# A change to a kernel

A Trainium2 kernel in raw Bass. Each change is traced through the code before it is run; then its result is given, and at the end why.

## The inputs

From the reference program:

~~~python
kernel_name = 'mk_gnn_preln_d2_gnn_r8_310ea3'
~~~

The reference program's inputs, by name, type and shape:

~~~text
x: float32 [6250, 64]
src: int32 [206250]
dst: int32 [206250]
L0_gnn_W1: float32 [64, 128]
L0_gnn_b1: float32 [128]
L0_gnn_W2: float32 [128, 128]
L0_gnn_b2: float32 [128]
L0_gnn_W3: float32 [128, 128]
L0_gnn_b3: float32 [128]
L0_gnn_W4: float32 [128, 64]
L0_gnn_b4: float32 [64]
L1_gnn_WM1: float32 [64, 128]
L1_gnn_bM1: float32 [128]
L1_gnn_WM2: float32 [128, 128]
L1_gnn_bM2: float32 [128]
L1_gnn_WM3: float32 [128, 64]
L1_gnn_bM3: float32 [64]
L1_gnn_WU1: float32 [128, 128]
L1_gnn_bU1: float32 [128]
L1_gnn_WU2: float32 [128, 128]
L1_gnn_bU2: float32 [128]
L1_gnn_WU3: float32 [128, 64]
L1_gnn_bU3: float32 [64]
~~~

## The kernel

This version passes the check below. Parts that the changes do not touch are left out, as marked.

~~~python
from contextlib import ExitStack
import numpy as np
import concourse.bass as bass
from concourse import mybir
ACT = mybir.ActivationFunctionType
ALU = mybir.AluOpType
AX = mybir.AxisListType
F32 = mybir.dt.float32
F16 = mybir.dt.float16
BF16 = mybir.dt.bfloat16
FP8 = mybir.dt.float8e4
I32 = mybir.dt.int32
U16 = mybir.dt.uint16
U8 = mybir.dt.uint8
N = 6250
E = 206250
NB = 49
TAIL = N - 128 * 48
EP, EC = 125, 1650
RUN = 110
NPV = EC // RUN
NG = 25
SLOT = 64
NT = 13
TILE_BYTES = NB * 512
EPS = 1e-5
HIGH_NIBBLES = -0x0F0F0F10
ORDER1 = list(range(13))
ORDER2 = [11, 10, 9, 12] + list(range(9))
ORDER3 = [8, 7, 6, 5, 4, 3, 2, 1, 0, 9, 10, 11, 12]
def tile_groups(t):
    return [24] if t == 12 else [2 * t, 2 * t + 1]
def tile_windows(t):
    return 53 if t == 12 else 256
def tile_blocks(t):
    return [(48, 0, TAIL)] if t == 12 else [(4 * t + j, 128 * j, 128) for j in range(4)]
def group_pairs(g):
    return 53 if g == 24 else 128
# ... lines 39 to 53 left out
    def __init__(self, sem):
        self.sem = sem
        self.n = 0
        self.items = []
        self.seen = {}
    def wait(self, *tokens):
        for tok in tokens:
            if tok is None or tok[1] == 0:
                continue
            sem, v = tok
            if self.seen.get(id(sem), 0) < v:
                self.seen[id(sem)] = v
                self.items.append((None, sem, v))
    def do(self, f, *tokens, inc=True):
        self.wait(*tokens)
        if inc:
            self.n += 1
        self.items.append((f, self.sem if inc else None, 1))
        return (self.sem, self.n)
    def dma(self, f, line, *tokens):
        self.wait(*tokens)
        line.n += 16
        self.items.append((f, line.sem, 16))
        return (line.sem, line.n)
    def play(self, e):
        for f, sem, v in self.items:
            if f is None:
                e.wait_ge(sem, v)
            elif sem is None:
                f(e)
            else:
                f(e).then_inc(sem, v)
class Line:
    def __init__(self, sem):
        self.sem = sem
        self.n = 0
def general_path(nc, sem, at, d, ps, ID):
    NBLK, ROWS = NB * 128, NB * 128 + 128
    internal = lambda name, f, rows=NBLK: nc.dram_tensor(name, (rows, f), F32, kind="Internal").ap()
# ... lines 93 to 96 left out
    def new(name, shape, dt=F32):
        o = cur[0]
        cur[0] += (int(np.prod(shape[1:])) * mybir.dt.size(dt) + 31) // 32 * 32
        return at("g_" + name, o, shape, dt)
    SI = new("src", [EP, EC], I32)
    DI = new("dst", [EP, EC], I32)
    DF = new("dstf", [EP, EC])
    ZERO = new("zero", [128, 50 * 128])
    W = {}
# ... lines 106 to 108 left out
    ROW = {n: new("r" + n, [128, f]) for n, f in (("b2", 128), ("b4", 64), ("bM3", 64), ("bU3", 64))}
    COL = {n: new("c" + n, [128, 1]) for n in ("b1", "b3", "bM1", "bM2", "bU1", "bU2")}
    LT = new("lower", [128, 128])
    DUMP = new("dump", [128, 1])
    IT = new("it", [128, 129], I32)
    SC = new("sc", [128, 1], I32)
    DC = new("dc", [128, 1])
    DB = new("db", [128, 128])
    EQ = new("eq", [128, 128])
    EL = new("el", [128, 128])
    ND = new("nd", [128, 4])
    TI = new("ti", [128, 1], I32)
    GV = new("gv", [128, 128])
    CV = new("cv", [128, 128])
# ... lines 123 to 127 left out
    SM = new("sm", [128, 16])
# ... lines 129 to 131 left out
    before = [None]
# ... lines 133 to 151 left out
        before[0] = (sems[key], count * total[key] + int(count > 1))
# ... lines 153 to 160 left out
            def body(i):
                for k in mine:
                    eng, f, inc, key, _ = lines[k]
                    if k > 0:
                        pk, done = lines[k - 1][3], lines[k - 1][4]
                        e.wait_ge(sems[pk], i * total[pk] + (done + first[pk]))
                        if eng == "gpsimd" and inc == 16:
                            e.sem_inc(aside)
                    elif count > 1:
                        e.wait_ge(sems[lk], i * total[lk] + 1)
                    f(e, i).then_inc(sems[key], inc)
# ... lines 172 to 221 left out
    def layer(o, w, v, b, f=128):
        return [te(lambda e, i: e.matmul(ps[0:128, 0, 0:128], w, v, start=True, stop=True)),
                ac(lambda e, i: e.activation(o, ps[0:128, 0, 0:128], ACT.Relu, bias=b))]
    def last_layer(o, w, v, row, f):
        return [te(lambda e, i: e.matmul(ps[:, 1, 0:f], v, w, start=True, stop=True)),
                ve(lambda e, i: e.tensor_tensor(o, ps[:, 1, 0:f], row, op=ALU.add))]
    def turn(o, v, f):
        return [te(lambda e, i: e.matmul(ps[0:f, 2, 0:128], v, ID[:, :], start=True, stop=True)),
                ac(lambda e, i: e.activation(o, ps[0:f, 2, 0:128], ACT.Copy))]
# ... lines 231 to 285 left out
def build_gnn(nc, x, src, dst, W1, b1, W2, b2, W3, b3, W4, b4,
              WM1, bM1, WM2, bM2, WM3, bM3, WU1, bU1, WU2, bU2, WU3, bU3, out, dbg=None):
    ctx = ExitStack()
    sem = lambda name: ctx.enter_context(nc.semaphore(name))
    bc = lambda ap, shape: ap.to_broadcast(shape)
    top = [16512]
    def region(nbytes):
        at = top[0]
        top[0] += (nbytes + 31) // 32 * 32
        assert top[0] <= 229344, top[0]
        return at
    def at(name, offset, shape, dt):
        return nc.alloc_sbuf_tensor_at(name, shape, dt, offset=offset)
    def new(name, shape, dt):
        size = int(np.prod(shape[1:])) * mybir.dt.size(dt)
        return at(name, region(size), shape, dt)
    def area(start, size):
        cur = [start]
        def take(name, shape, dt):
            o = cur[0]
            cur[0] += (int(np.prod(shape[1:])) * mybir.dt.size(dt) + 31) // 32 * 32
            assert cur[0] <= start + size, (name, cur[0] - start, size)
            return at(name, o, shape, dt)
        return take
# ... lines 310 to 315 left out
    OHB = [at(f"ohb{i}", rOH + i * 46080, [128, 256, 32], I32) for i in range(2)]
    OHA = [at(f"oha{i}", rOH + i * 46080 + 32768, [128, 256, 13], I32) for i in range(2)]
# ... lines 318 to 320 left out
    XR = later("xr", [128, NB, 64], F32)
    def halved(name, offset, n):
        return (at(name, offset, [128, n], F32), at(name + "h", offset, [128, n], F16),
                at(name + "l", offset + 2 * n, [128, n], F16))
# ... lines 325 to 327 left out
    RHL, QHL = (later(n, [128, 2, 512], F16) for n in ("rhl", "qhl"))
    COL2 = later("cols2", [128, 52], F32)
    VT2 = later("vt2", [128, 49], F32)
    HH = later("hh", [128, 4, 128], F16)
    SC3 = {n: later(f"{n}3", [128, 128], F32) for n in ("wa", "wb", "wc", "sr", "sv")}
    SC3.update({n: later(f"{n}3", [128, 128], I32) for n in ("se", "si")})
    AV = {}
# ... lines 335 to 339 left out
    def counts(i, t):
        return AV[i, t == 12]
    def a8(i, t):
        return counts(i, t)[:].rearrange("p a w -> p (a w)").bitcast(FP8).rearrange("p (a n) -> p a n", a=NB)
    def own(i, t):
        if t == 12:
            return counts(i, t)[0:TAIL, 48, :], ID8[0:TAIL, 0:TAIL].bitcast(U16)
        flat = counts(i, t)[:].rearrange("p a w -> p (a w)")[:, 1024 * t:1024 * t + 1280]
        return (flat.rearrange("p (j x) -> p j x", x=320)[:, :, 0:64],
                bc(ID8[:, :].bitcast(U16).unsqueeze(1), [128, 4, 64]))
    def flat_tile(i, t):
        return counts(i, t)[:].rearrange("p a w -> p (a w)").bitcast(U8)
    early = area(rOH + 46080, 46080)
    DSTS = early("dsts", [EP, EC], I32)
    SRCS = early("srcs", [EP, EC], I32)
    TAB = early("tab", [EP, EC], I32)
    early = area(rA[0], TILE_BYTES)
    LOW = early("low", [EP, NPV, 256], BF16)
    GCUM = early("gcum", [EP, NPV, NG], BF16)
    GONE = early("gone", [EP, NPV, NG], BF16)
    IOT = early("iot", [128, 256], BF16)
    GIO = early("gio", [128, NG], F32)
    GII = early("gii", [128, NG], I32)
    PU = early("pu", [EP, NPV], I32)
    PG = early("pg", [EP, NPV], I32)
    PUF = early("puf", [EP, NPV], F32)
    PGF = early("pgf", [EP, NPV], F32)
    early = area(rA[1], TILE_BYTES)
    X0 = early("x0", [128, NB, 64], F32)
    HF = early("hf", [128, NB, 64], F32)
    ID = new("ident", [128, 128], F32)
    IDB = new("identb", [128, 128], BF16)
    IDH = new("identh", [128, 128], F16)
# ... lines 373 to 380 left out
    WUT, WUH, WUL = halved("wut", region(512), 128)
    WUZ, WZH, WZL = halved("wuz", region(512), 128)
# ... lines 383 to 385 left out
    COLS = new("cols", [128, 16], F32)
    DF = new("df", [128, NG, 2], F32)
    D16 = new("d16", [128, NG, 2], I32)
    IDX = new("idx", [128, NG, 2], I32)
    BASE = new("base", [128, NG, 2], F32)
    PTR = new("ptr", [128, NG, 2], I32)
    PTF = new("ptf", [128, 4], F32)
    CNT = new("cnt", [128, 4], F32)
    VAL = new("val", [128, NT], F32)
    BIA = new("bia", [128, 512], BF16)
    ONB = new("onb", [128, 128], BF16)
    ST = new("st", [128, NB, 6], F32)
    LN = new("ln", [128, 6, NB], F32)
    FLG = new("flg", [128, 8], F32)
    FLI = new("fli", [1, 1], I32)
    ONE = new("one", [128, 1], F32)
    rZ = region(3 * 2048)
    ZT, RT, VT = (at(n, rZ + 2048 * i, [128, 512], F32) for i, n in enumerate(("zt", "rt", "vt")))
    early = area(rZ, 3 * 2048)
    SC = {n: early(f"{n}1", [128, 128], F32) for n in ("wa", "wb", "wc")}
    SC.update({n: early(f"{n}1", [128, 128], I32) for n in ("se", "si")})
    SC["sr"] = early("sr1", [128, 128], F32)
    BP = [early(f"bp{i}", [128, 128], BF16) for i in range(3)]
    ZHL = at("zhl", rZ, [128, 2, 512], F16)
    UCA = new("uca", [128, 8], F32)
    early = area(rZ + 2 * 2048, 2048)
    SV = SC["sv"] = early("sv", [128, 128], F32)
    gsize = 2 * 1760 + 2 * 1024 + 4 * 1024 + 512 + 2 * 2048 + 896
    rG = region(gsize)
    gat = area(rG, gsize)
    RB = [gat(f"rb{i}", [128, 4, RUN], I32) for i in range(2)]
    REC = [gat(f"rec{i}", [128, 4, SLOT], I32) for i in range(2)]
    FL = gat("fl", [128, 256], I32)
    FP = gat("fp", [128, 256], I32)
    FX = gat("fx", [128, 256], I32)
    FB = gat("fb", [128, 256], I32)
    FK = gat("fk", [128, 256], BF16)
    TF = [gat(f"tf{i}", [128, 4, 256], BF16) for i in range(2)]
    RM = gat("rm", [128, 4, RUN], BF16)
    gat = area(rG, gsize)
    ACC = gat("acc", [128, 1568], I32)
    rQ1 = rG + 6272
    Q1 = gat("q1", [128, 512], F32)
    OT = [gat(f"ot{i}", [128, 4, 64], F32) for i in range(2)]
    HN = gat("hn", [128, 4, 64], F32)
    ZC = gat("zc", [64, 512], F32)
    ONES = gat("ones", [128, 128], F32)
    W3X, WM2X, WU2X = (gat(n, [128, 128], F16) for n in ("w3x", "wm2x", "wu2x"))
    W4X, WM3X, WU3X = (gat(n, [128, 64], F16) for n in ("w4x", "wm3x", "wu3x"))
    SRC2 = at("src2", rOH + 2 * TILE_BYTES + 768, [EP, EC], I32)
    ps = ctx.enter_context(nc.psum_tensor("ps", [128, 8, 512], F32))
    psb = lambda: ps[:, 6, :].bitcast(BF16).rearrange("p (k w) -> p k w", k=4)
    tabD = nc.dram_tensor("tabD", (E, 1), I32, kind="Internal").ap()
    AD = nc.dram_tensor("AD", (NT, 128, TILE_BYTES), U8, kind="Internal").ap()
    S = Queue(sem("sp"))
    P = Queue(sem("pool"))
    V = Queue(sem("dve"))
    A = Queue(sem("act"))
    T = Queue(sem("pe"))
    line = lambda name: Line(sem("d_" + name))
    def pool(f, *tokens):
        return P.do(f, (P.sem, P.n), *tokens)
    ld = {}
    def load(q, name, dst_ap, src_ap, *tok):
        ld[name] = q.dma(lambda e: e.dma_start(dst_ap, src_ap), line(name), *tok)
# ... lines 451 to 453 left out
    def load_x(k):
        a = slice(12 * k, 12 * k + 12)
        load(S, f"x{k}", X0[:, a, :], x[128 * a.start:128 * a.stop, :].rearrange("(a p) f -> p a f", p=128))
        if k == 3:
            load(S, "x4", X0[0:TAIL, 48, :], x[6144:N, :], t_x0z)
    load_x(0)
    load_x(1)
    CI = {n: i for i, n in enumerate(["b1", "b3", "bM1", "bM2", "bU1", "bU2"])}
    col = lambda n: COLS[:, CI[n]:CI[n] + 1]
    PHALF = COLS[:, 6:7]
    S3C = COLS[:, 7:8]
    S2C = COLS[:, 8:9]
    UC = COLS[:, 9:10]
    C520 = COLS[0:64, 10:11]
    SIXTEEN = COLS[:, 12:13]
    EXPECT = COLS[:, 13:14]
    IOTI = RT[:, 0:256].bitcast(I32)
    t_ioti = pool(lambda e: e.iota(IOTI, pattern=[[1, 256]], base=0, channel_multiplier=0))
    t_gii = pool(lambda e: e.iota(GII[:, :], pattern=[[1, NG]], base=0, channel_multiplier=0))
    t_iot = A.do(lambda e: e.activation(IOT[:, :], IOTI, ACT.Copy), t_ioti)
    t_gio = A.do(lambda e: e.activation(GIO[:, :], GII[:, :], ACT.Copy), t_gii)
    t_onb = pool(lambda e: e.memset(ONB[:, :], 1.0))
    IDI = VT[:, 0:128].bitcast(I32)
    t_idi = pool(lambda e: e.iota(IDI, pattern=[[1, 128]], base=0, channel_multiplier=-1))
    t_id = pool(lambda e: e.tensor_scalar(ID[:, :], IDI, 0.0, None, op0=ALU.is_equal), t_idi)
    t_idb = A.do(lambda e: e.activation(IDB[:, :], ID[:, :], ACT.Copy), t_id)
    t_id8 = A.do(lambda e: e.activation(ID8[:, :], ID[:, :], ACT.Copy), t_id)
    t_idh = A.do(lambda e: e.activation(IDH[:, :], ID[:, :], ACT.Copy, scale=2.0 ** -9))
    DFI = VT[:, 128:178].bitcast(I32)
    t_dfi = pool(lambda e: e.iota(DFI, pattern=[[256, NG], [1, 2]], base=0, channel_multiplier=2))
    t_df = A.do(lambda e: e.activation(DF[:].rearrange("p g r -> p (g r)"), DFI, ACT.Copy), t_dfi)
    t_d16 = pool(lambda e: e.iota(D16[:].rearrange("p g r -> p (g r)"), pattern=[[4096, NG], [16, 2]],
                                  base=0, channel_multiplier=32))
# ... lines 487 to 506 left out
    C = ps[:, 7, 0:50].rearrange("p (r g) -> p r g", r=2)
    for j in range(NPV):
        tl = V.do(lambda e, j=j: e.tensor_scalar(LOW[:, j, :], IOT[0:EP, :], PUF[:, j:j + 1], None, op0=ALU.is_gt))
        T.do(lambda e, j=j: e.matmul(C, ONB[0:EP, :], bc(GCUM[:, j, :].unsqueeze(1), [EP, 2, NG]),
                                     start=(j == 0), stop=False), tl, t_onb, inc=False)
# ... lines 512 to 518 left out
    for ch in range(2):
# ... lines 520 to 522 left out
        t_tabD.append(S.dma(lambda e, c=c: e.dma_start(tabP[:, c], TAB[:, c]), line(f"tab{ch}"), t_tab))
# ... lines 524 to 528 left out
    t_r, t_ptr, t_k, t_rm, t_fld, t_fb, t_fx, t_tr, t_tf = {}, {}, {}, {}, {}, {}, {}, {}, {}
    def gather_runs(s):
        t = ORDER1[s]
        toks = []
        for q, g in enumerate(tile_groups(t)):
            n = group_pairs(g)
            for r in range(2):
                c = 2 * q + r
                toks.append(P.dma(lambda e, c=c, g=g, r=r, n=n: e.indirect_dma_start(
                    RB[s % 2][0:n, c, :], None, dstR,
                    bass.IndirectOffsetOnAxis(ap=IDX[:].rearrange("p g r -> p (g r)")[0:n, 2 * g + r:2 * g + r + 1], axis=0)),
                    l_rb[s % 2][c], t_idx, t_rm.get(s - 2)))
        t_r[s] = toks
    def refine(s):
        t = ORDER1[s]
        gs = tile_groups(t)
        n, g0, m = group_pairs(gs[0]), gs[0], 2 * len(gs)
        flat = lambda b: b[:].rearrange("p g r -> p (g r)")[0:n, 2 * g0:2 * g0 + m]
        V.wait(*t_r[s], t_df)
        for c in range(m):
            a = t_rm[s] = V.do(lambda e, c=c: e.tensor_scalar(RM[0:n, c, :], RB[s % 2][0:n, c, :], flat(DF)[:, c:c + 1], None,
                                                              op0=ALU.is_lt, op1=ALU.add, accum_out=CNT[0:n, c:c + 1]))
        a = V.do(lambda e: e.tensor_tensor(PTF[0:n, 0:m], CNT[0:n, 0:m], flat(BASE), op=ALU.add), a, t_base)
        t_ptr[s] = V.do(lambda e: e.tensor_scalar(flat(PTR), PTF[0:n, 0:m], float(E - SLOT), None, op0=ALU.min), a)
    def gather_edges(s):
        t = ORDER1[s]
        toks = []
        for q, g in enumerate(tile_groups(t)):
            n = group_pairs(g)
            for r in range(2):
                c = 2 * q + r
                toks.append(P.dma(lambda e, c=c, g=g, r=r, n=n: e.indirect_dma_start(
                    REC[s % 2][0:n, c, :], None, tabD,
                    bass.IndirectOffsetOnAxis(ap=PTR[:].rearrange("p g r -> p (g r)")[0:n, 2 * g + r:2 * g + r + 1], axis=0)),
                    l_rec[s % 2][c], t_ptr[s], *t_tabD, t_fb.get(s - 2)))
        t_k[s] = toks
# ... lines 565 to 579 left out
    def high_digit(s):
        t = ORDER1[s]
        n, m = group_pairs(tile_groups(t)[0]), 2 * len(tile_groups(t))
        t_fld[s] = A.do(lambda e: e.activation(FK[0:n, 0:64 * m], FX[0:n, 0:64 * m], ACT.Relu, bias=SIXTEEN[0:n, :],
                                               scale=-1.0, accum_out=VAL[0:n, t:t + 1]), t_fx[s], t_tr.get(s - 1), t_cst)
    def transposes(s):
        t = ORDER1[s]
        last = None
        T.wait(t_fld[s], t_fb[s], t_tf.get(s - 1), t_idb, t_mlp_v.get("bank6"))
        fb = FB[:, :].bitcast(BF16).rearrange("p (c two) -> p c two", two=2)
        fp = FP[:, :].bitcast(BF16).rearrange("p (c two) -> p c two", two=2)
# ... lines 591 to 596 left out
        t_tr[s] = last
    t_oh, t_bld, t_ev = {}, {}, {}
    def take_fields(s):
        w = tile_windows(ORDER1[s])
        A.do(lambda e: e.activation(TF[s % 2][:, 0:2, 0:w], psb()[:, 0:2, 0:w], ACT.Copy), t_tr[s], t_oh.get(s - 2))
        yield
        t_tf[s] = t_tf["bank6"] = A.do(lambda e: e.activation(TF[s % 2][:, 2:4, 0:w], psb()[:, 2:4, 0:w], ACT.Copy,
                                                              scale=PHALF), t_cst)
# ... lines 605 to 617 left out
    def units(t):
        w = tile_windows(t)
        u = []
        for a in range(0, w, 20):
            n = min(20, w - a)
            u.append((a, [n // 2, n // 2] if n % 2 == 0 else [min(10, n), n - min(10, n)]))
        return u
# ... lines 625 to 628 left out
    def build_unit(s, u):
# ... lines 630 to 643 left out
        buf = counts(s % 2, t)
        A.wait(tok, t_c, tk.get("h1") if s else None)
        if ns[0] == ns[1]:
            n = ns[0]
# ... lines 648 to 660 left out
    def add_own(s):
        v, one = own(s % 2, ORDER1[s])
        t_own[s] = V.do(lambda e: e.tensor_tensor(v, v, one, op=ALU.add), t_ev[s], t_id8)
    l_spill = [line("spill0"), line("spill1")]
    t_spill = {}
    def spill(s):
        t = ORDER1[s]
        nb = NB * 2 * tile_windows(t)
        pieces = 4 if s + 3 < NT else 1
        for k in range(pieces):
            c = slice(nb * k // pieces, nb * (k + 1) // pieces)
            t_spill[t] = S.dma(lambda e, c=c: e.dma_start(AD[t, :, c], flat_tile(s % 2, t)[:, c]), l_spill[s % 2],
                               t_own[s], t_spill.get(t))
    def norm_stats(blocks):
        for a in blocks:
            tk["st"] = V.do(lambda e, a=a: e.bn_stats(ST[:, a, :], X0[:, a, :]), ld[f"x{a // 12}"])
# ... lines 677 to 694 left out
    def norm_apply(a, b):
        for a0 in range(a, b, 6):
            a1 = min(a0 + 6, b)
            for k in range(a0, a1):
                t_hf = A.do(lambda e, k=k: e.activation(HF[:, k, :], X0[:, k, :], ACT.Relu, bias=LN[:, 5, k:k + 1],
                                                        scale=LN[:, 4, k:k + 1]), tk["ln"])
            t_hi = A.do(lambda e, a0=a0, a1=a1: e.activation(H1[:, a0:a1, 0:64], HF[:, a0:a1, :], ACT.Copy), t_hf)
            yield
        norm_apply.high = t_hi
    def norm_low(a, b):
        tk["h1"] = pool(lambda e: e.tensor_tensor(H1[:, a:b, 64:128], HF[:, a:b, :], H1[:, a:b, 0:64],
                                                  op=ALU.subtract), norm_apply.high)
    def absolute(dst_ap, src_ap, *tok):
        return V.do(lambda e: e.tensor_scalar(dst_ap.bitcast(I32), src_ap.bitcast(I32), 0x7FFFFFFF, None,
                                              op0=ALU.bitwise_and), *tok)
# ... lines 710 to 723 left out
    def weight_steps():
        WA, WB, WC, SR = (SC[n] for n in ("wa", "wb", "wc", "sr"))
# ... lines 726 to 802 left out
    def weight_steps3():
        yield from halves("wu1", WUT, WUH, WUL, None, None, 64, 8.0, 2.0 ** -12, ld["wuh"], ld["wuhb"], ld["bU1"])
        yield from halves("wuz", WUZ, WZH, WZL, None, S3C, 64, 4160.0, 1.0, tk["s3c"], ld["wuz"], ld["wuzb"])
        yield from results("wu1", col("bU1"), "wu1", "wuz")
        yield from halves("wu2", WU2T, WU2H, WU2L, WU2X, lay["wu1"]["back"], 128, 32768.0, 1.0, ld["wu2"], ld["bU2"])
        yield from results("wu2", col("bU2"), "wu2")
        yield from halves("wu3", WU3T, WU3H, WU3L, WU3X, lay["wu2"]["back"], 128, None, 1.0, ld["wu3"])
# ... lines 810 to 862 left out
            V.do(lambda e, k=k: e.scalar_tensor_tensor(lay[k]["scale"], lay[k]["unit"], 2048.0, cs["sr"], op0=ALU.mult,
                                                       op1=ALU.mult))
# ... lines 865 to 868 left out
    t_mlp_v = {}
# ... lines 870 to 879 left out
        def one(k, i):
            tok = T.do(lambda e: e.matmul(z, H1[:, i, :], v[:, i, :], start=(k == 0), stop=(k == NB - 1)),
                       t_ev[s], t_zt.get(s - 2), tk["w2s"] if s else None, tk["h1"], t_own[s] if i in mine else None,
                       inc=(k == NB - 1))
            if k == NB - 1:
                t_agg[s] = tok
# ... lines 886 to 888 left out
    def mlp1_take(s):
        n = 2 * tile_windows(ORDER1[s])
        t_zt[s] = A.do(lambda e: e.activation(ZT[:, 0:n], ps[:, 4 + s % 2, 0:n], ACT.Copy), t_agg[s], t_mlp_v.get(("w1", s - 1)),
                        tk["w2s"])
    def mlp1_a(s):
        n = 2 * tile_windows(ORDER1[s])
        t_mlp_v["w1", s] = T.do(lambda e: e.matmul(ps[:, 6, 0:n], W1S[:, :], ZT[:, 0:n], start=True, stop=True),
                                t_zt[s], tk["w1s"], t_tf.get("bank6"), tk["w2s"])
        t_mlp_v["bank6"] = t_mlp_v["r", s] = A.do(lambda e: e.activation(RT[:, 0:n], ps[:, 6, 0:n], ACT.Relu, bias=col("b1")),
                               t_mlp_v["w1", s], t_mlp_v.get(("w2", s - 1)), ld["b1"])
    def mlp1_b(s):
        t = ORDER1[s]
        bl = tile_blocks(t)
        m, w = bl[0][2], 128 * len(bl)
        T.do(lambda e: e.matmul(ps[0:m, 7, 0:w], ONB[:, 0:m], BIA[:, 0:w], start=True, stop=False),
             t_mlp_v.get(("lo", s - 1)), tk["w2s"], t_onb, t_idx, inc=False)
        for k, (blk, c0, _) in enumerate(bl):
            tok = T.do(lambda e, c0=c0, last=(k == len(bl) - 1): e.matmul(
                ps[0:m, 7, c0:c0 + 128], RT[:, c0:c0 + m], W2S[:, :], start=False, stop=last), t_mlp_v["r", s])
        t_mlp_v["w2", s] = tok
        b0, nb = bl[0][0], len(bl)
        v3 = ps[0:m, 7, 0:w].rearrange("p (b f) -> p b f", f=128)
        t_mlp_v["hi", s] = A.do(lambda e: e.activation(H2[0:m, b0:b0 + nb, 0:128], v3, ACT.Relu), t_mlp_v["w2", s])
    def mlp1_lo(s):
        t = ORDER1[s]
        bl = tile_blocks(t)
        m, nb, b0 = bl[0][2], len(bl), bl[0][0]
        v3 = ps[0:m, 7, 0:128 * nb].rearrange("p (b f) -> p b f", f=128)
        t_h2[t] = t_mlp_v["lo", s] = V.do(lambda e: e.scalar_tensor_tensor(
            H2[0:m, b0:b0 + nb, 128:256], v3, 0.0, H2[0:m, b0:b0 + nb, 0:128],
            op0=ALU.max, op1=ALU.subtract), t_mlp_v["hi", s])
    l_a = [line(f"a{i}") for i in range(4)]
    l_ot = [line("ot0"), line("ot1")]
    t_ld, t_z2, t_or, m2, t_h3, t_h2t = {}, {}, {}, {}, {}, {}
    spans = lambda t: (tile_blocks(t)[0][0], len(tile_blocks(t)), tile_blocks(t)[0][2])
    def reload(order, i, key, *tokens):
        t = order[i]
        nb = NB * 2 * tile_windows(t)
        b = buf2(i) if key == 2 else buf3(i)
        t_ld[key, i] = S.dma(lambda e: e.dma_start(flat_tile(b, t), AD[t, :, 0:nb]), l_a[b], t_spill[t], *tokens)
    def buf2(i):
        return (i + 1) % 4
    def buf3(i):
        return buf2(12 - i % 4)
    def agg2(i):
        t = ORDER2[i]
        n = 2 * tile_windows(t)
        v = a8(buf2(i), t)
        z = ps[:, i % 2, 0:n]
        steps = []
        def one(blk, half, first, last):
            tok = T.do(lambda e: e.matmul(z, H2[:, blk, 128 * half:128 * half + 128], v[:, blk, :], start=first, stop=last),
                       t_ld.get((2, i)), m2.get(("zt", i - 2)), t_h2[12 if blk == 48 else blk // 4], t_own[L], inc=last)
            if last:
                t_z2[i] = tok
        for blk in range(NB):
            for half in range(2):
                steps.append(lambda blk=blk, half=half: one(blk, half, blk + half == 0, blk + half == NB))
        return steps
    def check_tile(i):
        t = ORDER2[i]
        flat = counts(buf2(i), t)[:].rearrange("p a w -> p (a w)")
        if t == 12:
            parts = [(ACC[:, :].bitcast(U16)[:, 0:NB * 53], flat)]
        else:
            parts = [(ACC[:, :], flat.bitcast(I32)[:, 1568 * k:1568 * k + 1568]) for k in range(4)]
        for acc, part in parts:
            yield
            t_or[i] = t_or["last"] = V.do(lambda e, acc=acc, part=part: e.tensor_tensor(acc, acc, part, op=ALU.bitwise_or),
                                          t_or["last"], t_ld.get((2, i)), t_own[L])
    def parts_of(f, high, low, *tokens):
        h = A.do(lambda e: e.activation(high, f, ACT.Copy, scale=2.0 ** -11), *tokens)
        return V.do(lambda e: e.scalar_tensor_tensor(low, high, -2048.0, f, op0=ALU.mult, op1=ALU.add), h)
    def relu_parts(m_, key, i, F, HL, bank, n, name, tok, *free):
        o = lay[name]
        r = A.do(lambda e: e.activation(F[:, 0:n], ps[:, bank, 0:n], ACT.Relu, bias=o["bias"], scale=o["scale"]),
                 tok, tk[name], *free)
        m_[key, i] = r
        return parts_of(F[:, 0:n], HL[:, 0, 0:n], HL[:, 1, 0:n], r)
    def products(bank, n, high, low, extra, HL, name, *tokens):
        T.wait(*tokens, tk[name])
        T.do(lambda e: e.matmul(ps[:, bank, 0:n], high[:, :], HL[:, 0, 0:n], start=True, stop=False), inc=False)
        T.do(lambda e: e.matmul(ps[:, bank, 0:n], low[:, :], HL[:, 0, 0:n], start=False, stop=False), inc=False)
        return T.do(lambda e: e.matmul(ps[:, bank, 0:n], extra[:, :], HL[:, 1, 0:n], start=False, stop=True))
    def node_products(bank, bl, high, low, extra, HL, name, *tokens):
        T.wait(*tokens, tk[name])
        m = bl[0][2]
        for k, (_, c0, _) in enumerate(bl):
            for j, (part, w) in enumerate(((0, high), (0, low), (1, extra))):
                last = k == len(bl) - 1 and j == 2
                tok = T.do(lambda e, k=k, c0=c0, j=j, part=part, w=w: e.matmul(
                    ps[0:m, bank, 64 * k:64 * k + 64], HL[:, part, c0:c0 + m], w[:, :], start=(j == 0), stop=(j == 2)), inc=last)
        return tok
    def chain2(i):
        t = ORDER2[i]
        n = 2 * tile_windows(t)
        b0, nb, m = spans(t)
        bl = tile_blocks(t)
        cols = slice(128 * b0, 128 * b0 + n)
        b64 = lambda bank: ps[0:m, bank, 0:64 * nb].rearrange("p (b f) -> p b f", f=64)
        z = ps[:, i % 2, 0:n]
        m2["zt", i] = A.do(lambda e: e.activation(RT[:, 0:n], z, ACT.Copy, scale=2048.0), t_z2[i], m2.get(("q2lo", i - 1)),
                           t_mlp_v["w2", NT - 1])
        zl = parts_of(RT[:, 0:n], ZHL[:, 0, 0:n], ZHL[:, 1, 0:n], m2["zt", i], m2.get(("a", i - 1)), t_mlp_v["w1", NT - 1])
        yield
        m2["a", i] = products(6, n, W3H, W3L, W3X, ZHL, "w3", zl, m2.get(("v3", i - 1)), t_mlp_v["r", NT - 1])
        lo = relu_parts(m2, "r", i, RT, RHL, 6, n, "w3", m2["a", i], m2.get(("e", i - 1)), t_mlp_v["w2", NT - 1])
        yield
        b = node_products(7, bl, W4H, W4L, W4X, RHL, "w4", lo, m2.get(("q2", i - 1)), t_mlp_v["lo", NT - 1])
        x2 = V.do(lambda e: e.scalar_tensor_tensor(XR[0:m, b0:b0 + nb, :], b64(7), lay["w4"]["unit"][0:m, :],
                                                   XR[0:m, b0:b0 + nb, :], op0=ALU.mult, op1=ALU.add), b, tk["xr"])
        for k in range(nb):
            st = V.do(lambda e, k=k: e.bn_stats(ST[0:m, b0 + k, :], XR[0:m, b0 + k, :]), x2)
        sl = slice(b0, b0 + nb)
        L = lambda j: LN[0:m, j, sl]
        V.do(lambda e: e.tensor_tensor(L(0), ST[0:m, sl, 1], ST[0:m, sl, 4], op=ALU.add), st)
# ... lines 1005 to 1016 left out
        for k in range(nb):
            h = A.do(lambda e, k=k: e.activation(HN[0:m, k, :], XR[0:m, b0 + k, :], ACT.Relu,
                                                 bias=LN[0:m, 5, b0 + k:b0 + k + 1], scale=LN[0:m, 4, b0 + k:b0 + k + 1]),
                     q, m2.get(("tr", i - 1)))
        hi = A.do(lambda e: e.activation(HH[0:m, 0:nb, 0:64], HN[0:m, 0:nb, :], ACT.Copy), h)
        lo = V.do(lambda e: e.tensor_tensor(HH[0:m, 0:nb, 64:128], HN[0:m, 0:nb, :], HH[0:m, 0:nb, 0:64],
                                            op=ALU.subtract), hi)
        yield
        for k, (blk, c0, mm) in enumerate(bl):
            m2["tr", i] = T.do(lambda e, k=k, c0=c0: e.matmul(ps[:, 5, c0:c0 + m], HH[0:m, k, :], IDH[0:m, 0:m],
                                                              start=True, stop=True), lo, m2.get(("h2t", i - 1)))
        t_h2t[t] = m2["h2t", i] = A.do(lambda e: e.activation(H2T[:, cols], ps[:, 5, 0:n], ACT.Copy, scale=512.0), m2["tr", i])
        t_xb[t] = pool(lambda e: e.tensor_tensor(XR[0:m, b0:b0 + nb, :], XR[0:m, b0:b0 + nb, :],
                                                 bc(BU3R[0:m, :].unsqueeze(1), [m, nb, 64]), op=ALU.add), h, ld["bu3"])
        yield
        T.do(lambda e: e.matmul(ps[:, 6, 0:n], WM1H[:, :], H2T[:, cols], start=True, stop=False),
             m2["h2t", i], tk["wm1"], m2["r", i], inc=False)
        c = T.do(lambda e: e.matmul(ps[:, 6, 0:n], WM1L[:, :], H2T[:, cols], start=False, stop=True))
        m2["q1lo", i] = lo = relu_parts(m2, "q1", i, Q1, QHL, 6, n, "wm1", c, m2.get(("d", i - 1)))
        yield
        d = m2["d", i] = products(7, n, WM2H, WM2L, WM2X, QHL, "wm2", lo, x2)
        m2["q2lo", i] = lo = relu_parts(m2, "q2", i, RT, RHL, 7, n, "wm2", d, b)
        yield
        m2["e", i] = node_products(6, bl, WM3H, WM3L, WM3X, RHL, "wm3", lo, m2["q1", i])
        v3 = VT[0:m, 0:64 * nb].rearrange("p (b f) -> p b f", f=64)
        m2["v3", i] = V.do(lambda e: e.scalar_tensor_tensor(v3, b64(6), 2.0 ** -3, bc(BM3R[0:m, :].unsqueeze(1), [m, nb, 64]),
                                                            op0=ALU.mult, op1=ALU.add), m2["e", i], m2.get(("lo", i - 1)))
        m2["lo", i] = parts_of(v3, H3[0:m, sl, 0:64], H3[0:m, sl, 64:128], m2["v3", i], t_h3z)
        t_h3[t] = m2["lo", i]
    m3, t_z3, t_out = {}, {}, {}
    t_apart = {}
    def take_own(i):
        t = ORDER3[i]
        v, one = own(buf3(i), t)
        t_apart[i] = V.do(lambda e: e.tensor_tensor(v, v, one, op=ALU.subtract), t_ld.get((3, i)),
                          t_z2[12 - i] if i < 4 else None, t_id8)
    def agg3(i):
        t = ORDER3[i]
# ... lines 1055 to 1057 left out
        steps = []
        order = [blk for tt in ORDER2 for blk, _, _ in tile_blocks(tt)]
        def one(k, blk):
            tok = T.do(lambda e: e.matmul(z, H3[:, blk, :], v[:, blk, :], start=(k == 0), stop=(k == NB - 1)),
                       t_ld.get((3, i)), m3.get(("zt", i - 4)), t_h3[12 if blk == 48 else blk // 4],
                       m2["zt", NT - 1 if i >= 3 else NT - 2], t_apart[i], inc=(k == NB - 1))
            if k == NB - 1:
                t_z3[i] = tok
        for k, blk in enumerate(order):
            steps.append(lambda k=k, blk=blk: one(k, blk))
        return steps
    def chain3(i):
        t = ORDER3[i]
        n = 2 * tile_windows(t)
        b0, nb, m = spans(t)
        bl = tile_blocks(t)
        cols = slice(128 * b0, 128 * b0 + n)
        T.do(lambda e: e.matmul(ps[:, 5, 0:n], WUH[:, :], H2T[:, cols], start=True, stop=False),
             t_h2t[t], tk["wu1"], m3.get(("h", i - 1)), m2["h2t", NT - 1], inc=False)
        q = T.do(lambda e: e.matmul(ps[:, 5, 0:n], WUL[:, :], H2T[:, cols], start=False, stop=True))
        m3["h", i] = A.do(lambda e: e.activation(Q1[:, 0:n], ps[:, 5, 0:n], ACT.Identity, bias=lay["wu1"]["bias"],
                                                 scale=lay["wu1"]["scale"]), q, m3.get(("qlo", i - 1)), m2["q1lo", NT - 1])
        z = ps[:, (i + 1) % 4, 0:n]
        z2 = ZHL[:].rearrange("p h n -> p (h n)")
        q = A.do(lambda e: e.activation(ZC[:, 0:n], z[64:128, :], ACT.Copy), t_z3[i],
                 m3.get(("zt", i - 1)))
        m3["zt", i] = V.do(lambda e: e.scalar_tensor_tensor(VT[0:64, 0:n], z[0:64, :], 2048.0, ZC[:, 0:n], op0=ALU.mult,
                                                            op1=ALU.add), q,
                           m3.get(("zl", i - 1)), m2["lo", NT - 1])
        m3["zl", i] = parts_of(VT[0:64, 0:n], z2[0:64, 0:n], z2[64:128, 0:n], m3["zt", i], m3.get(("a", i - 1)),
                               m2["a", NT - 1])
        yield
        T.do(lambda e: e.matmul(ps[:, 6, 0:n], WZH[:, :], z2[:, 0:n], start=True, stop=False),
             m3["zl", i], tk["wu1"], m3.get(("o", i - 1)), m2["v3", NT - 1], inc=False)
        m3["a", i] = T.do(lambda e: e.matmul(ps[:, 6, 0:n], WZL[:, :], z2[:, 0:n], start=False, stop=True))
        f = RT[:, 0:n]
        m3["r", i] = V.do(lambda e: e.scalar_tensor_tensor(f, ps[:, 6, 0:n], lay["wuz"]["scale"], Q1[:, 0:n], op0=ALU.mult,
                                                           op1=ALU.add), m3["a", i], m3["h", i], m2["q2lo", NT - 1])
        r = A.do(lambda e: e.activation(f, f, ACT.Relu), m3["r", i])
        lo = parts_of(f, RHL[:, 0, 0:n], RHL[:, 1, 0:n], r, m3.get(("b", i - 1)), m2["e", NT - 1])
        yield
        m3["b", i] = products(7, n, WU2H, WU2L, WU2X, RHL, "wu2", lo, m3.get(("q", i - 1)), m2["q2", NT - 1])
        m3["qlo", i] = lo = relu_parts(m3, "q", i, Q1, QHL, 7, n, "wu2", m3["b", i], m3.get(("c", i - 1)), m2["d", NT - 1])
        yield
        m3["c", i] = node_products(6, bl, WU3H, WU3L, WU3X, QHL, "wu3", lo, m3["r", i])
        m3["o", i] = V.do(lambda e: e.scalar_tensor_tensor(
            OT[i % 2][0:m, 0:nb, :], ps[0:m, 6, 0:64 * nb].rearrange("p (b f) -> p b f", f=64), lay["wu3"]["unit"][0:m, :],
            XR[0:m, b0:b0 + nb, :], op0=ALU.mult, op1=ALU.add), m3["c", i], t_xb[t], t_out.get(i - 2))
        rows = out[128 * b0:128 * b0 + n, :]
        t_out[i] = S.dma(lambda e: e.dma_start(rows.rearrange("(b p) f -> p b f", p=m), OT[i % 2][0:m, 0:nb, :]),
                         l_ot[i % 2], m3["o", i])
    t_xb = {}
    def take(gen, n):
        for _ in range(n):
            next(gen, None)
    gather_runs(0)
    S.wait(*t_r[0])
    load_x(2)
    load_x(3)
    load(S, "w1", W1S[0:64, :], W1)
    load(S, "w1b", W1S[64:128, :], W1)
    load(S, "w2", W2S[:, :], W2)
    for n, b in (("b1", b1), ("b3", b3), ("bM1", bM1), ("bM2", bM2), ("bU1", bU1), ("bU2", bU2)):
        load(S, n, COLS[:, CI[n]:CI[n] + 1], b.unsqueeze(1))
    load(S, "b2", B2R[:, :], bc(b2.unsqueeze(0), [128, 128]))
    load(S, "w3", W3S[:, :], W3)
    load(S, "w4", W4T[:, :], W4)
    load(S, "b4", B4R[:, :], bc(b4.unsqueeze(0), [128, 64]))
# ... lines 1126 to 1152 left out
    take(norm, 9)
    tk["w1s"] = A.do(lambda e: e.activation(W1S[:, :], W1S[:, :], ACT.Copy, scale=0.125), ld["w1"], ld["w1b"])
    weights = weight_steps()
    apply = norm_apply(24, NB)
# ... lines 1157 to 1188 left out
    L = NT - 1
    w2 = iter(())
    AT_U = {0: (7, 2, 3, 5), 1: (4, 6, 7, 9)}
    for s in range(NT):
        if s >= 1:
            add_own(s - 1)
            spill(s - 1)
        agg = agg1(s - 1) if s >= 1 else []
        nu = len(units(ORDER1[s]))
        oh = onehots(s + 1) if s + 1 < NT else iter(())
        tfs = iter(())
        done = 0
        at_u = AT_U.get(s, (2, 6, 7, 9))
        for u in range(13):
# ... lines 1203 to 1231 left out
            if s == L and u == nu:
                load(S, "xr", XR[:, 0:48, :], x[0:6144, :].rearrange("(a p) f -> p a f", p=128), t_bld[L], t_bld[L - 1])
                load(S, "xrt", XR[0:TAIL, 48, :], x[6144:N, :])
                reload(ORDER2, 1, 2)
                reload(ORDER2, 2, 2)
                load(S, "src2", SRC2[:, :], src.rearrange("(p c) -> p c", c=EC))
                load(S, "wu2", WU2T[:, :], WU2)
                load(S, "wu3", WU3T[:, :], WU3)
                load(S, "bu3", BU3R[:, :], bc(bU3.unsqueeze(0), [128, 64]))
                t_or["last"] = V.do(lambda e: e.memset(ACC[:, :], 0), t_tr[L])
                w2 = weight_steps2()
            take(w2, 4)
            for _ in range(4):
                take(oh, 1)
# ... lines 1246 to 1256 left out
    for f in agg1(L):
        f()
    t_h3z = pool(lambda e: e.memset(H3[96:128, 48, :], 0.0), t_agg[L])
    def expectation():
        a = V.do(lambda e: e.tensor_scalar(SRC2[:, :], SRC2[:, :], 9, None, op0=ALU.logical_shift_right), ld["src2"])
        yield
        tk["exp"] = A.do(lambda e: e.activation(SRC2[:, :], SRC2[:, :], ACT.Copy, accum_out=EXPECT[0:EP, :]), a, t_cst)
    def sweep(nsteps, agg, parts):
        for p in range(nsteps):
            for f in parts.get(p, ()):
                f()
            agg[p]()
    for i in range(NT):
        agg = agg2(i)
        n = len(agg)
        parts = {}
        def put(frac, f):
            parts.setdefault(min(n - 1, int(frac * n)), []).append(f)
        if i == 0:
            for k in range(n):
                parts.setdefault(k, []).append(lambda: next(w2, None))
            for j, at_n in ((L - 1, 0.02), (L, 0.2)):
                if j == L:
                    put(at_n - 0.03, lambda: mlp1_take(L))
                put(at_n, lambda j=j: mlp1_a(j))
                put(at_n + 0.08, lambda j=j: mlp1_b(j))
                put(at_n + 0.12, lambda j=j: mlp1_lo(j))
        elif ORDER2[i] == 12:
            ch = chain2(i - 1)
            for fr in (0.0, 0.5):
                put(fr, lambda ch=ch: next(ch, None))
        elif ORDER2[i - 1] == 12:
            for fr in (0.0, 0.24, 0.38, 0.43, 0.48, 0.53, 0.58):
                put(fr, lambda ch=ch: next(ch, None))
            ch2 = chain2(i - 1)
            for fr in (0.35, 0.6, 0.66, 0.82, 0.88, 0.91, 0.94, 0.97, 0.99):
                put(fr, lambda ch2=ch2: next(ch2, None))
        else:
            ch = chain2(i - 1)
            for fr in (0.0, 0.07, 0.14, 0.36, 0.52, 0.60, 0.68, 0.78, 0.90):
                put(fr, lambda ch=ch: next(ch, None))
        if i == 1:
            ex = expectation()
            put(0.48, lambda: next(ex, None))
            put(0.92, lambda: next(ex, None))
        if i == 5:
            w3 = weight_steps3()
        if i >= 5:
            for fr in (0.20, 0.22, 0.24, 0.26, 0.28, 0.30, 0.41, 0.43, 0.45, 0.47, 0.49):
                put(fr, lambda: next(w3, None))
        orc = check_tile(i)
        for fr in (0.0, 0.26, 0.40, 0.59, 0.73) if ORDER2[i - 1] == 12 else (0.0, 0.01, 0.07, 0.58, 0.68):
            put(fr, lambda orc=orc: next(orc, None))
        sweep(n, agg, parts)
        for _ in orc:
            pass
        for _ in w2:
            print("w2 left")
        if i + 4 < NT:
            reload(ORDER2, i + 4, 2, t_z2[i], t_or[i])
    def verdict():
        w = 1568
        a = t_or["last"]
        while w > 49:
            w //= 2
# ... lines 1322 to 1333 left out
        verdict.tok = V.do(lambda e: e.tensor_tensor(FLI[0:1, 0:1], ps[0:1, 4, 1:2], FLG[0:1, 2:3], op=ALU.add), a)
    for _ in w3:
        print("w3 left")
    judge = verdict()
    for i in range(NT):
        agg = agg3(i)
        parts = {}
        if i == 0:
            first = agg
            continue
        if i == 1:
            for k in range(3):
                take_own(k)
            agg = first[:-4] + agg[:-4] + first[-4:] + agg[-4:]
        n = len(agg)
        def put(frac, f):
            parts.setdefault(min(n - 1, int(frac * n)), []).append(f)
        if 1 < i < NT - 1:
            put(0.9, lambda: take_own(i + 1))
        if i == 1:
            ch = chain2(NT - 1)
            for fr in (0.0, 0.07, 0.14, 0.34, 0.50, 0.58, 0.66, 0.74, 0.82):
                put(fr, lambda ch=ch: next(ch, None))
        else:
            if i == 2:
                ch = chain3(0)
                for fr in (0.0, 0.1, 0.25, 0.4):
                    put(fr, lambda ch=ch: next(ch, None))
            ch = chain3(i - 1)
            for fr in (0.0, 0.15, 0.45, 0.7) if i > 2 else (0.45, 0.55, 0.7, 0.85):
                put(fr, lambda ch=ch: next(ch, None))
            if i > 2:
                put(0.8, lambda: next(judge, None))
        sweep(n, agg, parts)
        for k in (0, 1) if i == 1 else (i,):
            if k + 4 < NT:
                reload(ORDER3, k + 4, 3, t_z3[k], t_or["last"])
    for _ in chain3(NT - 1):
        pass
    for i in range(NT - 2, NT):
        S.wait(t_out[i])
    t_flag = verdict.tok
    S.wait(t_flag)
    if dbg is not None:
        for name, ap_fn, toks in (("H2", lambda: H2[:].rearrange("p a f -> p (a f)"), []),
# ... lines 1379 to 1386 left out
    G = general_path(nc, sem, at, dict(
# ... lines 1388 to 1390 left out
    def run(name, q, e):
        q.play(e)
        bad = e.alloc_register(f"bad_{name}")
        e.reg_load(bad, FLI[0:1, 0:1])
        with e.If_ne(bad, 0):
            G(name, e)
    with nc.Block() as block:
        @block.sync
        def _(e):
            run("sync", S, e)
        @block.gpsimd
        def _(e):
            run("gpsimd", P, e)
        @block.vector
        def _(e):
            run("vector", V, e)
        @block.scalar
        def _(e):
            run("scalar", A, e)
        @block.tensor
        def _(e):
            run("tensor", T, e)
    ctx.close()
_INS = ['x', 'src', 'dst',
# ... lines 1415 to 1417 left out
_OUTS = [((6250, 64), 'float32')]
def kernel(**inputs):
# ... lines 1420 to 1425 left out
    for name in _INS:
        a = _np.ascontiguousarray(inputs[name])
        arrays[f"in_{name}_dram"] = a
        args.append(nc.dram_tensor(f"in_{name}_dram", a.shape, _mybir.dt.from_np(a.dtype), kind="ExternalInput").ap())
    for i, (shape, dtype) in enumerate(_OUTS):
        dt = _mybir.dt.from_np(_np.dtype(dtype))
        args.append(nc.dram_tensor(f"out_{i}_dram", shape, dt, kind="ExternalOutput").ap())
# ... lines 1433 to 1437 left out
~~~

## The check

Each version is built for the chip and then run in the instruction-level simulator with its race detector on. The run must end, and the outputs must be finite and agree with the reference within bounds. A version can fail by a data race, a semaphore race, a deadlock, NaN or inf, wrong values, a read of memory that it has not written, or a refusal by the build. The simulator fills memory that was never written with NaN and refuses most reads of bytes that still belong to an earlier tile. The race detector takes semaphore waits and drains, with what follows from them, as order. Queue order serves between TensorE's matmuls and transposes, except in the row-tile case below; on another engine it does not order a compute instruction's write after an earlier compute instruction's read, whatever the distance. It also counts as data races, when nothing orders them, two engines on one PSUM bank and 32-partition quadrant, reads included; two matmuls from different row tiles of one tiling mode into one bank and quadrant; and two Pool instructions in which different Q7 cores both read or both write the same 16 partitions, the cores being counted from each operand's start partition. A wait on an engine's compute instruction covers its earlier compute instructions. Most reads of SBUF or PSUM bytes last written under another tensor's name are refused, padding included.

## Change 1, to the kernel above

~~~diff
--- before.py
+++ after.py
@@ -1266,15 +1266,18 @@
             for f in parts.get(p, ()):
                 f()
             agg[p]()
+    def put(frac, f):
+        parts.setdefault(min(n - 1, int(frac * n)), []).append(f)
+    def spread(gen, *fracs):
+        for fr in fracs:
+            put(fr, lambda: next(gen, None))
+        return gen
     for i in range(NT):
         agg = agg2(i)
         n = len(agg)
         parts = {}
-        def put(frac, f):
-            parts.setdefault(min(n - 1, int(frac * n)), []).append(f)
         if i == 0:
-            for k in range(n):
-                parts.setdefault(k, []).append(lambda: next(w2, None))
+            spread(w2, *(k / n for k in range(n)))
             for j, at_n in ((L - 1, 0.02), (L, 0.2)):
                 if j == L:
                     put(at_n - 0.03, lambda: mlp1_take(L))
@@ -1282,31 +1285,20 @@
                 put(at_n + 0.08, lambda j=j: mlp1_b(j))
                 put(at_n + 0.12, lambda j=j: mlp1_lo(j))
         elif ORDER2[i] == 12:
-            ch = chain2(i - 1)
-            for fr in (0.0, 0.5):
-                put(fr, lambda ch=ch: next(ch, None))
+            ch = spread(chain2(i - 1), 0.0, 0.5)
         elif ORDER2[i - 1] == 12:
-            for fr in (0.0, 0.24, 0.38, 0.43, 0.48, 0.53, 0.58):
-                put(fr, lambda ch=ch: next(ch, None))
-            ch2 = chain2(i - 1)
-            for fr in (0.35, 0.6, 0.66, 0.82, 0.88, 0.91, 0.94, 0.97, 0.99):
-                put(fr, lambda ch2=ch2: next(ch2, None))
+            spread(ch, 0.0, 0.24, 0.34, 0.39, 0.49, 0.60)
+            spread(chain2(i - 1), 0.40, 0.66, 0.71, 0.86, 0.90, 0.92, 0.95, 0.99)
         else:
-            ch = chain2(i - 1)
-            for fr in (0.0, 0.07, 0.14, 0.36, 0.52, 0.60, 0.68, 0.78, 0.90):
-                put(fr, lambda ch=ch: next(ch, None))
+            spread(chain2(i - 1), 0.0, 0.11, 0.23, 0.42, 0.52, 0.57, 0.68, 0.80)
         if i == 1:
-            ex = expectation()
-            put(0.48, lambda: next(ex, None))
-            put(0.92, lambda: next(ex, None))
+            spread(expectation(), 0.48, 0.92)
         if i == 5:
             w3 = weight_steps3()
         if i >= 5:
-            for fr in (0.20, 0.22, 0.24, 0.26, 0.28, 0.30, 0.41, 0.43, 0.45, 0.47, 0.49):
-                put(fr, lambda: next(w3, None))
+            spread(w3, *(0.83 + 0.01 * k for k in range(12)))
         orc = check_tile(i)
-        for fr in (0.0, 0.26, 0.40, 0.59, 0.73) if ORDER2[i - 1] == 12 else (0.0, 0.01, 0.07, 0.58, 0.68):
-            put(fr, lambda orc=orc: next(orc, None))
+        spread(orc, *((0.0, 0.25, 0.40, 0.61, 0.73) if ORDER2[i - 1] == 12 else (0.0, 0.005, 0.43, 0.575, 0.81)))
         sweep(n, agg, parts)
         for _ in orc:
             pass
@@ -1346,24 +1338,20 @@
                 take_own(k)
             agg = first[:-4] + agg[:-4] + first[-4:] + agg[-4:]
         n = len(agg)
-        def put(frac, f):
-            parts.setdefault(min(n - 1, int(frac * n)), []).append(f)
         if 1 < i < NT - 1:
-            put(0.9, lambda: take_own(i + 1))
+            put(0.9, lambda i=i: take_own(i + 1))
         if i == 1:
-            ch = chain2(NT - 1)
-            for fr in (0.0, 0.07, 0.14, 0.34, 0.50, 0.58, 0.66, 0.74, 0.82):
-                put(fr, lambda ch=ch: next(ch, None))
+            spread(chain2(NT - 1), 0.0, 0.10, 0.22, 0.40, 0.50, 0.55, 0.66, 0.77)
+        elif i == 2:
+            spread(chain3(0), 0.0, 0.22, 0.45, 0.68)
+            ch = spread(chain3(1), 0.6, 0.85)
+        elif i == 3:
+            spread(ch, 0.0, 0.22)
+            spread(chain3(2), 0.2, 0.4, 0.62, 0.85)
         else:
-            if i == 2:
-                ch = chain3(0)
-                for fr in (0.0, 0.1, 0.25, 0.4):
-                    put(fr, lambda ch=ch: next(ch, None))
-            ch = chain3(i - 1)
-            for fr in (0.0, 0.15, 0.45, 0.7) if i > 2 else (0.45, 0.55, 0.7, 0.85):
-                put(fr, lambda ch=ch: next(ch, None))
-            if i > 2:
-                put(0.8, lambda: next(judge, None))
+            spread(chain3(i - 1), 0.0, 0.24, 0.5, 0.76)
+        if i > 2:
+            spread(judge, 0.8)
         sweep(n, agg, parts)
         for k in (0, 1) if i == 1 else (i,):
             if k + 4 < NT:
~~~

### Trace

1. Hunks in order.
   - `put` moves above the loops, and `spread` puts one `next(gen, None)` at each fraction.
   - i == 0: `w2` is advanced through `spread`, at `k / n`.
   - ORDER2[i] == 12: chain2(2) at 0.0 and 0.5.
   - ORDER2[i-1] == 12: the rest of chain2(2) gets 6 advances in place of 7, and chain2(3) gets 8 in place of 9. Buffers include RT, ZHL, RHL, VT, Q1 and QHL; banks are 0, 1, 5, 6 and 7.
   - Other trips: chain2 gets 8 advances in place of 9.
   - `expectation` keeps its fractions. `w3` gets 12 advances from 0.83. `check_tile` fractions move.
   - Third pass: `take_own` binds i; chain2(12) gets 8 advances; chain3(0), chain3(1) and chain3(2) are spaced so that they overlap; `judge` stays at 0.8.

2. Do the moved names resolve? `put` reads `parts` and `n` of build_gnn at call time. Both loops set `parts = {}` and `n = len(agg)` before the calls. `spread` binds `gen` as its own parameter, so each lambda keeps its generator. `take_own` is bound by `lambda i=i`, and the old late binding ran within the same trip. Nothing changes here.

3. `w2` at i == 0: n = 49 * 2 = 98. `int(k / n * n)` can round to k - 1 for some k, which puts two advances in one step. The number stays 98 and the order of w2's own steps stays. The body of weight_steps2 is left out, so its neighbours are not judged further.

4. How many parts has chain2? The printed yields follow zl, the "r" relu, the HH subtraction, t_xb, q1lo and q2lo: six, so seven parts are printed. Lines 1005 to 1016 are left out and may hold more. The new lists total 8 in every place: 2 + 6, 8, 8 and 8. The gaps also suggest eight parts: in 0.0, 0.11, 0.23, 0.42, 0.52, 0.57, 0.68, 0.80 the short gap 0.52 to 0.57 suits the transpose with its copy, and the equal gaps after it suit the two relu_parts stages. With eight, the parts are 1 zt/zl, 2 "r", 3 statistics, 4 HN/HH, 5 transpose, 6 q1, 7 q2, 8 wm3. This count is an inference, not printed. Nine parts would leave `m2["lo", 12]` unset; seven would make the last advance empty.

5. Ordinary trip, i = 6: chain2(5) runs parts 1 to 8 at steps 0, 10, 22, 41, 50, 55, 66 and 78, all inside the trip. Chain2(6) starts in the next trip, so `m2.get(("q2lo", i - 1))`, `("e", i - 1)` and `("lo", i - 1)` all find tokens. RT, RHL and VT keep their waits. This place closes.

6. Trip i = 4 overlaps two chains. Chain2(2) has run parts 1 and 2 at i = 3. Its parts 3 to 8 fall at int(98 * f) = 0, 23, 33, 38, 48, 58. Chain2(3) falls at 39, 64, 69, 84, 88, 90, 93, 97. So part 1 of chain2(3) is issued at step 39, after q1 of chain2(2) at 38 and before its q2 at 48.

7. Which waits does part 1 of chain2(3) get? `A.do(... activation(RT[:, 0:n], z, ACT.Copy, scale=2048.0), t_z2[i], m2.get(("q2lo", i - 1)), ...)`. The key ("q2lo", 2) is set only at step 48, so get gives None. Is the write of RT over the old "r" values still safe? The V read of RT for chain2(2)'s RHL lies before `q`, on which the HN activations wait through `q, m2.get(("tr", i - 1))`. A has thus seen V past that read. That side closes.

8. Then `zl = parts_of(RT...)`: A writes the high half, and V reads f = RT[:, 0:106] in `scalar_tensor_tensor(low, high, -2048.0, f, ...)`. ORDER2[3] is 12, so n is 106. At step 48 chain2(2) runs `relu_parts(m2, "q2", i, RT, RHL, 7, n, "wm2", d, b)`, in which A writes RT[:, 0:512] (ORDER2[2] = 9). Is that write ordered after V's read?
   - It waits for d, b and tk["wm2"].
   - d is `products(7, n, ..., "wm2", lo, x2)`, where lo is q1lo of chain2(2), V's instruction from step 38, before the zl read in V's queue.
   - b and x2 are older.
   - TensorE's agg2(4) steps 39 to 47 wait for t_ld, m2["zt", 2], t_h2 and t_own, all older.
   - check_tile at step 39 adds a V instruction on which A does not wait.
   - w3 does not start until i == 5.
   No printed wait carries V's zl count to A before the q2 write.

9. How did the earlier schedule close the same pair? Chain2(3) began at int(0.35 * 98) = 34 and q1 of chain2(2) came at step 42. V's q1lo then followed the zl read; d waited for q1lo and A waited for d. A wait on an engine's compute instruction covers its earlier compute instructions, so RT was protected transitively. Moving q1 to 38 and the start to 39 swaps those two V instructions and removes that cover. The Trainium skill's architecture page says engines run in parallel and synchronise only through semaphores, so nothing else orders A's write after V's read.

10. Does the same overlap hurt ZHL, RHL or VT? ZHL is rewritten after m2["a", 2], known since i = 3. RHL in part 2 of chain2(3), at 64, waits for m2["e", 2], recorded at 58. VT follows m2["lo", 2], also recorded at 58. All three close.

11. chain3 overlap. It prints three yields, so four parts.
   - Trip i = 2 has chain3(0) at 0, 0.22, 0.45, 0.68 and chain3(1) at 0.6 and 0.85. Part 1 of chain3(1) needs ("qlo", 0), recorded at 0.45; ("a", 0) and ("zl", 0) are earlier. Its part 2 needs ("o", 0), recorded at 0.68.
   - Trip i = 3 has chain3(1) at 0 and 0.22 and chain3(2) from 0.2, needing ("qlo", 1) at 0 and then ("o", 1) by 0.4.
   - agg3(5) finds ("zt", 1), and agg3(6) finds ("zt", 2).
   Every get is filled in time.

12. `w3` has 8 trips of 12 = 96 advances against 88 before. halves and results are partly left out, so their banks are not judged. `check_tile` has five advances and is drained by `for _ in orc`, so t_or[i] exists before reload.

13. Weighing: under the eight-part reading, the first fault is the write-after-read on RT between ACT's q2 relu of chain2(2) and DVE's low-part read of chain2(3). It exists in program structure at every timing. The doubt is the hidden yield count: with seven parts, q2 would fall at step 38, before 39, and the wait would be present. The forecast is a data race.

Verdict before the run: it fails with a data race (chance of passing: 30 in 100).

### Result

The version failed with a data race.

~~~text
RaceCondition: Single-core race (core 0)
WRITE(rt_147) without proper synchronization with prior op READ(rt_147) which is DVE instruction #1098, but this WRITE is only synchronized with DVE instructions through #1097.
Prior Instruction I-2654 : DVE TensorScalarPtr wait:S[act]>=359 out=[dt.float16@zhl_158_set+512:[[1024, 128], [1, 106]]] in=[dt.float16@zhl_158_set:[[1024, 128], [1, 106]], -2048, dt.float32@rt_147_set:[[512, 128], [1, 106]]] op0=AluOpType.mult reverse0=False op1=AluOpType.add reverse1=False apply_transpose=False is_tensor_scalar_addr=False is_scalar_tensor_tensor=True is_tensor_tensor_scan=False negate_second_output=False  update:S[dve]++1
Current Instruction I-4754 : ACT Activation wait:S[pe]>=389 out=[dt.float32@rt_147_set:[[512, 128], [1, 512]]] in=[dt.float32@ps_set+3584:[[4096, 128], [1, 512]], dt.float32@cols2_67_set+21:[[52, 128], [1, 1]], dt.float32@cols2_67_set+23:[[52, 128], [1, 1]], 0] func=ActivationFunctionType.Relu  update:S[act]++1
~~~

## Trying a fix

Step 8 found it, and step 9 the swap behind it. READ DVE #1098 is the `zl` low half of chain2(3), 106 columns; the ACT write of 512 columns from bank 7 is the "q2" relu of chain2(2). Its wait, pe 389, reaches DVE only through #1097. The relu lacks a token for that `zl`.

~~~diff
--- before.py
+++ after.py
@@ -990,5 +990,6 @@
         m2["zt", i] = A.do(lambda e: e.activation(RT[:, 0:n], z, ACT.Copy, scale=2048.0), t_z2[i], m2.get(("q2lo", i - 1)),
                            t_mlp_v["w2", NT - 1])
-        zl = parts_of(RT[:, 0:n], ZHL[:, 0, 0:n], ZHL[:, 1, 0:n], m2["zt", i], m2.get(("a", i - 1)), t_mlp_v["w1", NT - 1])
+        zl = m2["zl", i] = parts_of(RT[:, 0:n], ZHL[:, 0, 0:n], ZHL[:, 1, 0:n], m2["zt", i], m2.get(("a", i - 1)),
+                                    t_mlp_v["w1", NT - 1])
         yield
         m2["a", i] = products(6, n, W3H, W3L, W3X, ZHL, "w3", zl, m2.get(("v3", i - 1)), t_mlp_v["r", NT - 1])
@@ -1036,5 +1037,5 @@
         yield
         d = m2["d", i] = products(7, n, WM2H, WM2L, WM2X, QHL, "wm2", lo, x2)
-        m2["q2lo", i] = lo = relu_parts(m2, "q2", i, RT, RHL, 7, n, "wm2", d, b)
+        m2["q2lo", i] = lo = relu_parts(m2, "q2", i, RT, RHL, 7, n, "wm2", d, b, m2.get(("zl", i + 1)))
         yield
         m2["e", i] = node_products(6, bl, WM3H, WM3L, WM3X, RHL, "wm3", lo, m2["q1", i])
~~~

At step 48 the "q2" relu of chain2(2) finds the token recorded at step 39, so ACT waits for DVE's read, which itself waited for ACT's high half. Elsewhere the get gives None. The awaited DVE instruction needs only work queued earlier, so no deadlock follows. The remaining risk is a second race hidden so far, most likely from the moved `w3` steps, whose banks are partly left out, or from the closer chains. A pass is more likely than not. Chance of passing: 77 in 100.

The patched version passed the check.

The run confirms that one token closes the race and that no second fault lay behind it in the check; the patched version was not run on a chip. The patch cures the fault and keeps every new fraction. It gives up only the freedom of the ACT "q2" relu to run before DVE's `zl` read. That the "q2" relu of chain2(2) comes at step 48, after `zl` at step 39, rests on step 4's inferred eight parts, since lines 1005 to 1016 are left out. "Elsewhere the get gives None" does not rest on that count: in every other trip all advances of one chain2 come before the first advance of the next chain2.

## Why change 1 failed

The check's rule decides: a read on one engine must be covered by a wait before another engine overwrites its bytes. `m2.get(("q2lo", i - 1))` protects only the opposite order, in which the earlier chain's q2 is issued first. Before the change, `zl` preceded q1lo in DVE's queue, so the wait on `d` covered it.

On a chip (not run) the hazard is real: the Trainium skill's architecture page says engines synchronise only through semaphores. Harm depends on DVE lagging behind ACT.

The trace in hindsight. The real cause was reached. Steps 6, 8 and 9 decided it.

Step 4 is false in "the equal gaps after it": 0.57 to 0.68 is 0.11 and 0.68 to 0.80 is 0.12. Its count of eight parts was a guess over left-out lines. The race supports it, since with seven parts q2 would have come at 38, before 39. Step 7 also rests on left-out lines, where `q` is made.

The closings for ZHL, RHL and VT in step 10 hold against the printed tokens. Those for chain3 in step 11 do too. Step 12 left the `w3` banks open. The patched version keeps the moved `w3` lines and passes, so the check found no fault in them.

To carry over. When software-pipelined chains that share a scratch buffer are re-spaced, list the new issue order of each buffer's readers and writers, and check that every overwrite still waits for the token of the other chain's read or for another token that covers it, directly or through another engine's waits. A lookup such as `m2.get(("q2lo", i - 1))` gives no wait if the earlier chain has not yet recorded it.
